# A change to a kernel

A Trainium2 kernel in raw Bass. Each change is traced through the code before it is run; then its result is given, and at the end why.

## The inputs

From the reference program:

~~~python
kernel_name = 'mk_adj_resnorm_d1_adj_r2_4d28b4'
_drawn_inputs = setup_inputs
def setup_inputs(seed: int=0):
    np.random.seed(seed)
    _w = jnp.asarray
    def _rec_inputs():
        import jax
        import jax.numpy as jnp
        _gk = jax.random.key(seed)
        x = -0.0002928 + 1 * jax.random.normal(jax.random.fold_in(_gk, 1), (8, 1024, 256), jnp.float32)
        _a = jax.random.bernoulli(jax.random.fold_in(_gk, 2), 0.0078125, (8, 1024, 1024))
        adj = _a
        return (x, adj)
    x, adj = _rec_inputs()
    def _L0_gnn_setup():
        import jax, jax.numpy as jnp
        import numpy as np
        QUERY_DIM = 256
        HEADS = 4
        DIM_HEAD = 64
        INNER = HEADS * DIM_HEAD
        B, N = (4, 1024)
        key = jax.random.key(seed)
        ks = jax.random.split(key, 6)
        s = 1.0 / np.sqrt(QUERY_DIM)
        x = jax.random.normal(ks[0], (B, N, QUERY_DIM), dtype=jnp.float32)
        adjacency_mask = jax.random.randint(ks[1], (B, N, N), 0, 2) > 0
        Wq = jax.random.normal(ks[2], (QUERY_DIM, INNER), dtype=jnp.float32) * s
        Wk = jax.random.normal(ks[3], (QUERY_DIM, INNER), dtype=jnp.float32) * s
        Wv = jax.random.normal(ks[4], (QUERY_DIM, INNER), dtype=jnp.float32) * s
        Wo = jax.random.normal(ks[5], (INNER, QUERY_DIM), dtype=jnp.float32) * (1.0 / np.sqrt(INNER))
        bo = jnp.zeros((QUERY_DIM,), dtype=jnp.float32)
        return {'x': x, 'adjacency_mask': adjacency_mask, 'Wq': Wq, 'Wk': Wk, 'Wv': Wv, 'Wo': Wo, 'bo': bo}
    _L0_gnn_all = _L0_gnn_setup()
    _L0_gnn_in = {k: v for k, v in _L0_gnn_all.items() if k in ('Wq', 'Wk', 'Wv', 'Wo', 'bo')}
    del _L0_gnn_all
    return {'x': x, 'adj': adj, 'L0_gnn_Wq': _L0_gnn_in['Wq'], 'L0_gnn_Wk': _L0_gnn_in['Wk'], 'L0_gnn_Wv': _L0_gnn_in['Wv'], 'L0_gnn_Wo': _L0_gnn_in['Wo'], 'L0_gnn_bo': _L0_gnn_in['bo']}
def setup_inputs(seed=0):
    import zlib
    import numpy as np
    out = dict(_drawn_inputs(seed))
    spreads = {'L0_gnn_bo': (0.0, 0.1)}
    factors = {}
    for name, (base, spread) in spreads.items():
        noise = np.random.default_rng([zlib.crc32(name.encode()), seed]).standard_normal(out[name].shape)
        drawn = base * np.exp(spread * noise) if base else spread * noise
        out[name] = jnp.asarray(drawn.astype(out[name].dtype))
    for name, factor in factors.items():
        out[name] = (out[name] * factor).astype(out[name].dtype)
    return out
~~~

## The kernel

This version passes the check below. Parts that the changes do not touch are left out, as marked.

~~~python
from contextlib import ExitStack
import concourse.bass as bass
from concourse import mybir
F32 = mybir.dt.float32
F32R = mybir.dt.float32r
BF16 = mybir.dt.bfloat16
U8 = mybir.dt.uint8
ALU = mybir.AluOpType
ACT = mybir.ActivationFunctionType
AX_X = mybir.AxisListType.X
P = 128
HALF = 512
COLUMNS = (slice(0, 64), slice(64, 128))
BIG = 2.0 ** 80
BATCHES = 8
EPS = 1e-5
def phase_order(pp, first=False, last=False):
    extra = {
        0: {0: [("prj", 0)], 1: [("prj", 1)], 2: [("v", 3), ("split", 0)], 3: [("prj", 2)], 4: [("prj", 3)], 5: [("o", 0)],
            6: [("o", 1), ("conv", 0)], 7: [("o", 2)]},
        1: {0: [("prj", 0), ("split", 1)], 1: [("o", 3), ("conv", 1)], 2: [("prj", 1)], 3: [("prj", 2), ("dev", 0), ("conv", 2)],
            4: [("prj", 3), ("dev", 1)], 5: [("v", 0), ("scale", 0)], 6: [("v", 1), ("scale", 2), ("scale", 4)],
            7: [("v", 2), ("scale", 6), ("conv", 3)]},
    }[pp]
    after = {0: {6: [("st", 0)]}, 1: {1: [("st", 1), ("st", 2)], 2: [("agg", 0)], 3: [("st", 3)], 4: [("agg", 1)]}}[pp]
    if first:
        extra = {0: [("v", 3), ("conv", 3)], 1: [("prj", 0), ("split_w", 0)], 2: [("prj", 1)], 3: [("prj", 2)],
                 4: [("prj", 3), ("split", 0)], 6: [("conv", 0)]}
        after = {}
    if last and pp == 1:
        extra = {0: [("o", 3)], 2: [("dev", 0), ("dev", 1)], 4: [("scale", 0), ("scale", 2)], 5: [("scale", 4), ("scale", 6)]}
        after = {1: [("st", 1), ("st", 2)], 2: [("st", 3), ("agg", 0), ("agg", 1)]}
    blocks = []
    for n in range(8):
        order = [("mt", 0)] if first and n == 0 else []
        attention = [("att", n - 1)] if n else [("att_before", 7)]
        if last and pp == 1 and n == 7:
            order += [("s", (n, 0)), ("s", (n, 1)), ("norm_own", 0)] + attention
        elif n % 4 == 3:
            order += [("max", (n, 0)), ("max", (n, 1))] + attention + [("s", (n, 0)), ("s", (n, 1)), ("mt", n // 4 + 1)]
        else:
            order += [("max", (n, 0)), ("s", (n, 0)), ("s", (n, 1)), ("max", (n, 1))]
            if n % 4 == 0:
                order.append(("norm", n // 4))
            order += attention
        if n % 4 == 0:
            order.append(("raw", 0 if n else 1))
        order += after.get(n, [])
        if n % 4 == 1:
            order.append(("l", 0 if n > 4 else 1))
        order += extra.get(n, [])
        blocks.append(order)
    return blocks
ORDERS = [phase_order(0), phase_order(1)]
FIRST_ORDER = phase_order(0, first=True)
LAST_ORDERS = [phase_order(0, last=True), phase_order(1, last=True)]
def blocks_of(b, pp):
    if b == pp == 0:
        return FIRST_ORDER
    return (LAST_ORDERS if b == BATCHES - 1 else ORDERS)[pp]
def steps_of(b, pp):
    return [step for block in blocks_of(b, pp) for step in block]
PROLOGUE = [("prj", 0), ("prj", 1), ("max", (4, 0)), ("keep", 0), ("keep", 1), ("conv", 1), ("max", (5, 0)), ("prj", 2), ("keep", 2), ("max", (6, 0)),
            ("max", (7, 0)), ("prj", 3), ("keep", 3), ("max", (4, 1)), ("max", (5, 1)), ("conv", 2), ("v", 0), ("max", (6, 1)),
            ("v", 1), ("max", (7, 1)), ("v", 2)]
FIRST_MAXIMA = [(n - 4, a) for kind, (n, a) in [step for step in PROLOGUE if step[0] == "max"]]
UNITS = ((0, 0), (1, 0), (1, 1), (0, 1))
BANKS_OF = {"s": 2, "max": 2, "prj": 1, "mt": 1, "v": 1, "o": 1, "l": 1, "norm": 1, "norm_own": 1}
class BankRing:
    def __init__(self, banks):
        self.banks, self.n, self.held = banks, 0, [None] * len(banks)
    def skip(self, kind):
        self.n += BANKS_OF.get(kind, 0)
    def take(self, kind, idx, b, pp):
        got = []
        for part in range(BANKS_OF[kind]):
            k = self.n % len(self.banks)
            got.append((self.banks[k], self.held[k]))
            self.held[k] = (kind, (*idx, part) if BANKS_OF[kind] == 2 else idx, b, pp)
            self.n += 1
        return got
def masked_attention_residual_norm(nc, xt, x, adj, adjt, wq, wk, wv, wo, bo, out):
    B, N, D = x.shape
    H = 4
    DH = D // H
    PAIRS = H // 2
    T = N // P
    KT = D // P
    SCALE = DH ** -0.5
    RING = 4
    WARM = 9
    assert B == BATCHES and T == 8 and KT == 2 and DH == 64 and PAIRS == 2 and N == 2 * HALF
    xt_v = xt.rearrange("b (k p) n -> b p k n", p=P)
    x_v = x.rearrange("b (t p) d -> b p t d", p=P)
    out_v = out.rearrange("b (t p) d -> b p t d", p=P)
    adj_v = adj.rearrange("b (c t p) n -> b c p t n", p=P, t=2)
    adjt_v = adjt.rearrange("b (c t p) n -> b c p t n", p=P, t=2)
    w_v = [w.rearrange("(k p) n -> p k n", p=P) for w in (wq, wk, wv, wo)]
    with ExitStack() as ctx:
        def sb(name, shape, dt=F32):
            return ctx.enter_context(nc.sbuf_tensor(name, shape, dt))
        def psum(name, shape):
            return ctx.enter_context(nc.psum_tensor(name, shape, F32))
        def sem(name):
            return ctx.enter_context(nc.semaphore(name))
        w_sb = [sb(f"w{n}", [P, KT, D]) for n in ("q", "k", "v", "o")]
        bias_row = sb("bias_row", [P, D])
        ident = sb("ident", [P, P])
        ones = sb("ones", [P, DH])
        eps = sb("eps", [P, 1])
        two = sb("two", [P, 1])
        sel = sb("sel", [P, P], F32R)
        sel_col = sb("sel_col", [P, 1])
        sel_t = sb("sel_t", [P, T // 2])
        place = sb("place", [P, T // 2])
        place_t = sb("place_t", [P, T // 2, 2])
        mrow = sb("mrow", [P, HALF], F32R)
        xt_sb = sb("xt_sb", [P, KT, N])
        x_parts = [sb(f"x_{part}", [P, KT, N], F32R) for part in ("hi", "lo")]
        w_parts = [[sb(f"w{n}_{part}", [P, KT, D], F32R) for part in ("hi", "lo")] for n in ("q", "k", "v")]
        adj_u8 = [sb(f"adj_u8_{i}", [P, 2, N], U8) for i in range(3)]
        mask_n = sb("mask_n", [P, T, N], BF16)
        mask_t = sb("mask_t", [P, T, N], U8)
        staged = [sb(f"staged{i}", [P, 4, N], F32R) for i in range(2)]
        hi = [[t[:, 0], t[:, 2]] for t in staged]
        lo = [[t[:, 1], t[:, 3]] for t in staged]
        plain = sb("plain", [P, 2, N])
        v_sb = sb("v_sb", [P, T, D])
        probs = [sb(f"probs{i}", [P, 2, 2, HALF]) for i in range(RING)]
        psums = sb("psums", [P, 2, 2, HALF])
        raw = sb("raw", [P, 2, HALF])
        ot = sb("ot", [P, PAIRS, N])
        sums = sb("sums", [P, N])
        rsum = sb("rsum", [P, N])
        y = sb("y", [P, T, D])
        mx = sb("mx", [P, T, 2, 2])
        m = sb("m", [P, P])
        stats = sb("stats", [P, T, 6])
        mv = sb("mv", [P, T, 2])
        near = sb("near", [P, T])
        var = sb("var", [P, T])
        newton_t = sb("newton_t", [P, T])
        rstd = sb("rstd", [P, T])
        shift = sb("shift", [P, T])
        all_banks = [psum(f"ps{i}", [P, HALF]) for i in range(7)]
        ot_ps = psum("ot_ps", [P, HALF])
        names = ("wq_in wk_in wv_in wo_in bias_in xt_first wq2_in wk2_in xt0_in xt1_in adj_in0 adj_in1 adj_in2 mask0_in mask1_in mask2_in mask3_in x0_in x1_in out0_st out1_st w_pool "
                 "ident_set const_set sel_set st_full pv_done ot_out max_full mt_full prj_full prj_out v_full l_full o_full "
                 "masked max_red m_done mrow_done lo_done n_done half_done l_copied r_near newton weighed y_sum y_stat y_aggr "
                 "pair_done xh_done xl_done wh_done wl_done y_rstd y_tail tail_done y_done p_ready hi_done v_ready conv near_done sum_done xb_done")
        S = {n: sem(n) for n in names.split()}
        w_in = [S["wq_in"], S["wk_in"], S["wv_in"], S["wo_in"]]
        xt_in = [S["xt0_in"], S["xt1_in"]]
        adj_in = [S[f"adj_in{i}"] for i in range(3)]
        mask_in = [S[f"mask{c}_in"] for c in range(4)]
        x_in, out_st = [S["x0_in"], S["x1_in"]], [S["out0_st"], S["out1_st"]]
        def n_unit(s, n, a, h):
            return s * 32 + (4 * n + 2 * a + h + 1)
        def n_tile(s, n):
            return s * T + (n + 1)
        def n_max(s, i, a, h):
            if s == 0 and i < T // 2:
                return 2 * FIRST_MAXIMA.index((i, a)) + h + 1
            return s * 32 + (4 * i + 2 * a + h + 1)
        def n_half(s, f):
            return s * 2 + (f + 1)
        def n_sum(s, n):
            return s * 14 + (n // 4) * 7 + (n % 4) * 2 + 1
        def n_prj(s, k):
            return s * 4 + (k + 1)
        def n_four(b, c):
            return b * 4 + (c + 1)
        def max_of(s, n):
            return s + n // 4, (n + 4) % T
        def block_before(s, n):
            return (s, n - RING) if n >= RING else (s - 1, n - RING + T)
        def bank_free(kind, idx, b, pp):
            s = b * 2 + pp
            if kind == "s":
                return S["p_ready"], n_unit(s, *idx)
            if kind == "max":
                n, a, h = idx
                return S["max_red"], n_max(*max_of(s, n), a, h)
            if kind == "mt":
                return S["mrow_done"], n_half(s, idx)
            if kind == "prj":
                return S["prj_out"], n_prj(s + 1, idx)
            if kind == "v":
                return S["v_ready"], n_four(b + 1 if pp else b, idx)
            if kind == "l":
                return S["l_copied"], n_half(s - idx, idx)
            if kind == "norm":
                return S["n_done"], n_half(s - 1, idx)
            if kind == "norm_own":
                return S["n_done"], n_half(s, idx)
            return S["y_sum"], n_four(b - 1, idx)
        def present(kind, idx, pp, first, last):
            if kind == "prj":
                return not last or pp == 0
            if kind == "mt":
                return not (last and pp == 1 and idx == 2)
            if kind == "max":
                return not (last and pp == 1 and idx[0] >= T // 2)
            if kind == "v":
                return not (last and pp == 1)
            if kind in ("att_before", "norm") or kind in ("l", "raw") and idx == 1:
                return not (first and pp == 0)
            if kind == "split":
                return not last
            if kind in ("o", "st", "agg", "dev", "scale"):
                return not first
            return True
        def drive(body):
            for b in range(B):
                body(b, b % 2, b == 0, b == B - 1)
        block = ctx.enter_context(nc.Block())
        @block.sync
        def _(sp):
            def load_adj(b, c):
                n = n_four(b, c) - 1
                if n >= 3:
                    sp.wait_ge(S["conv"], n - 2)
                sp.dma_start(adj_u8[n % 3][:], adj_v[b, c]).then_inc(adj_in[n % 3], 16)
            def load_mask(b, c):
                if b > 0:
                    sp.wait_ge(S["masked"], n_unit(b * 2 - 1, 4 + c, 1, 1))
                sp.dma_start(mask_t[:, 2 * c:2 * c + 2], adjt_v[b, c]).then_inc(mask_in[c], 16)
            def load_xt(b, f):
                if b == 1:
                    sp.wait_ge(S["prj_full"], n_prj(1, 2 * f + 1))
                    sp.wait_ge(S["v_full"], n_four(0, 2 * f + 1))
                elif b > 1:
                    sp.wait_ge(S["xl_done"], n_half(b - 2, f))
                fs = slice(f * HALF, (f + 1) * HALF)
                sp.dma_start(xt_sb[:, :, fs], xt_v[b][:, :, fs]).then_inc(xt_in[f], 16)
            def store(b, f):
                sp.wait_ge(S["y_done"], b * T + (T // 2) * (f + 1))
                h = slice(f * T // 2, (f + 1) * T // 2)
                sp.dma_start(out_v[b][:, h], y[:, h]).then_inc(out_st[f], 16)
            def load_x(b, f):
                if b > 0:
                    store(b - 1, f)
                    sp.wait_ge(out_st[f], b * 16)
                h = slice(f * T // 2, (f + 1) * T // 2)
                sp.dma_start(y[:, h], x_v[b][:, h]).then_inc(x_in[f], 16)
            def body(b, par, first, last):
                if first:
                    load_xt(1, 1)
                if not last:
                    for c in range(1 if first else 0, 3):
                        load_adj(b + 1, c)
                if b + 2 < B:
                    load_xt(b + 2, 0)
                if not last:
                    load_adj(b + 1, 3)
                if b + 2 < B:
                    load_xt(b + 2, 1)
                if not last:
                    load_mask(b + 1, 0)
                load_x(b, 0)
                if not last:
                    load_mask(b + 1, 1)
                    load_mask(b + 1, 2)
                    load_mask(b + 1, 3)
                load_x(b, 1)
            sp.dma_start(xt_sb[:, 0, 0:HALF], xt_v[0][:, 0, 0:HALF]).then_inc(S["xt_first"], 16)
            sp.dma_start(xt_sb[:, 1, 0:HALF], xt_v[0][:, 1, 0:HALF]).then_inc(xt_in[0], 16)
            load_adj(0, 0)
            load_xt(0, 1)
            load_adj(0, 1)
            load_adj(0, 2)
            for n, late in enumerate(("wq2_in", "wk2_in")):
                sp.dma_start(w_sb[n][:, :, P:D], w_v[n][:, :, P:D]).then_inc(S[late], 16)
            sp.dma_start(w_sb[2][:], w_v[2]).then_inc(w_in[2], 16)
            sp.dma_start(w_sb[3][:], w_v[3]).then_inc(w_in[3], 16)
            sp.dma_start(bias_row[:], bo.rearrange("(a d) -> a d", a=1).to_broadcast([P, D])).then_inc(S["bias_in"], 16)
            for c in range(2):
                load_mask(0, c)
            load_adj(0, 3)
            for c in range(2, 4):
# ... lines 281 to 294 left out
        def _(pe):
            ring = BankRing(all_banks)
            def take(kind, idx, b, pp):
                banks = []
                for bank, before in ring.take(kind, idx, b, pp):
                    if before is not None:
                        pe.wait_ge(*bank_free(*before))
                    banks.append(bank)
                return banks
# ... lines 304 to 318 left out
            def attend_tile(s, n, a):
                pp, j, f = s % 2, 2 * (n % 4) + a, n // 4
                if j == 0 and s + f > 0:
                    pe.wait_ge(S["ot_out"], n_half(s, f) - 1)
                if a == 0 and pp == 0 and f == 0:
                    pe.wait_ge(S["v_ready"], n_four(s // 2, n))
                pe.wait_ge(S["p_ready"], n_unit(s, n, a, 1))
                for h in range(2):
                    c = (pp * 2 + h) * DH
                    last = nc.tensor.matmul(ot_ps[h * DH:(h + 1) * DH], v_sb[:, j, c:c + DH], probs[n % RING][:, h, a],
                                            start=(j == 0), stop=(j == T - 1))
                return last
            def attend(s, n):
                attend_tile(s, n, 0)
                attend_tile(s, n, 1).then_inc(S["pv_done"], 1)
            def maxima(s, i, a, banks):
                r = s % 2
                if i == 0:
                    pe.wait_ge(S["hi_done"], n_prj(s, 1 + a))
                if i == T // 2:
                    pe.wait_ge(S["hi_done"], n_prj(s, 3))
                for h in range(2):
                    own = slice(h * DH, (h + 1) * DH)
                    nc.tensor.matmul(banks[h][:], hi[r][0][own, i * P:(i + 1) * P], hi[r][1][own, a * HALF:(a + 1) * HALF],
                                     start=True, stop=True).then_inc(S["max_full"], 1)
            def rows(s, f, bank):
                pe.wait_ge(S["m_done"], n_half(s, f) * 2)
                nc.tensor.matmul(bank[:, 0:P], m[:], ident[:], start=True, stop=True).then_inc(S["mt_full"], 1)
            def first_project(pp, k, bank, late=None):
                which, f = UNITS[k]
                for kt in range(KT):
                    if kt and late is not None:
                        pe.wait_ge(late, 16)
                    for half in COLUMNS:
                        last = nc.tensor.matmul(bank[half], w_sb[which][:, kt, pp * P + half.start:pp * P + half.stop],
                                                xt_sb[:, kt, f * HALF:(f + 1) * HALF], start=(kt == 0), stop=(kt == KT - 1))
                last.then_inc(S["prj_full"], 1)
# ... lines 356 to 368 left out
            def values(c, bank):
                xh, xl = x_parts
                wh, wl = w_parts[2]
                terms = ((xh, wh), (xh, wl), (xl, wh))
                for t in range(2):
                    j = 2 * c + t
                    for n, (tokens, weights) in enumerate(terms):
                        for kt in range(KT):
                            last = nc.tensor.matmul(bank[:, t * D:(t + 1) * D], tokens[:, kt, j * P:(j + 1) * P], weights[:, kt, :],
                                                    start=(n == kt == 0), stop=(n == 2 and kt == KT - 1))
                last.then_inc(S["v_full"], 1)
            def first_values(c, bank):
                for t in range(2):
                    j = 2 * c + t
                    for kt in range(KT):
                        for half in COLUMNS:
                            last = nc.tensor.matmul(bank[half, t * D:(t + 1) * D], xt_sb[:, kt, j * P + half.start:j * P + half.stop],
                                                    w_sb[2][:, kt, :], start=(kt == 0), stop=(kt == KT - 1))
                last.then_inc(S["v_full"], 1)
            def row_sums(s, f, bank):
                pe.wait_ge(S["sum_done"], n_sum(s, 4 * f + 3))
                for h in range(2):
                    last = nc.tensor.matmul(bank[h * DH:(h + 1) * DH, :], ones[:], psums[:, h, f], start=True, stop=True)
                last.then_inc(S["l_full"], 1)
            def output(c, bank):
                for t in range(2):
                    i = 2 * c + t
                    for kt in range(KT):
                        for half in COLUMNS:
                            last = nc.tensor.matmul(bank[half, t * D:(t + 1) * D], ot[:, kt, i * P + half.start:i * P + half.stop],
                                                    w_sb[3][:, kt, :], start=(kt == 0), stop=(kt == KT - 1))
                last.then_inc(S["o_full"], 1)
            def body(b, par, first, last):
                for pp in range(2):
                    s = b * 2 + pp
                    for kind, idx in steps_of(b, pp):
                        if not present(kind, idx, pp, first, last):
                            ring.skip(kind)
                            continue
                        if kind == "att":
                            attend(s, idx)
                        elif kind == "att_before":
                            attend(s - 1, idx)
                        if kind not in BANKS_OF:
                            continue
                        if kind in ("norm", "norm_own"):
# ... lines 415 to 423 left out
                        elif kind == "mt":
                            rows(s, idx, banks[0])
                        elif kind == "prj" and first and pp == 0:
                            if idx < 2:
                                pe.wait_ge(S[("wq2_in", "wk2_in")[idx]], 16)
                            first_project(1, idx, banks[0])
                        elif kind == "prj":
                            project((s + 1) // 2, (pp + 1) % 2, idx, banks[0])
                        elif kind == "v" and first and pp == 0:
# ... lines 433 to 444 left out
            for kind, idx in PROLOGUE:
                if kind in ("conv", "keep"):
                    continue
                banks = take(kind, idx, -1, 1)
                if kind == "prj":
                    if idx == 1:
                        pe.wait_ge(S["wk_in"], 16)
# ... lines 452 to 467 left out
            def add_sums(part, start=False, stop=False):
                for c in range(2):
                    for h in range(2):
                        last = nc.tensor.matmul(sums_at[c][h * DH:(h + 1) * DH], ones[:], part[:, h, c * HALF // 2:(c + 1) * HALF // 2],
                                                start=start, stop=stop)
                    if stop:
                        last.then_inc(S["l_full"], 1)
# ... lines 475 to 492 left out
        def _(dve):
            ring = BankRing(all_banks)
            def mask(s, n, a, banks):
                j, f = 2 * (n % 4) + a, n // 4
                if s % 2 == 0 and f == 0 and a == 0:
                    dve.wait_ge(mask_in[n], 16 * (s // 2 + 1))
                for h in range(2):
                    dve.wait_ge(S["st_full"], n_unit(s, n, a, h))
                    nc.vector.scalar_tensor_tensor(out=banks[h][:], in0=mask_t[:, j, f * HALF:(f + 1) * HALF], scalar=-1.0, in1=banks[h][:],
                                                   op0=ALU.add, op1=ALU.add).then_inc(S["masked"], 1)
            def sum_pair():
                both = probs[6 % RING]
                dve.wait_ge(S["l_full"], n_half(2 * B - 1, 0))
                nc.vector.tensor_tensor(out=psums[:, :, 0], in0=both[:, :, 0], in1=both[:, :, 1], op=ALU.add).then_inc(S["pair_done"], 1)
# ... lines 507 to 522 left out
            def rows(s, f, bank):
                dve.wait_ge(S["mt_full"], n_half(s, f))
                rows = slice(0, DH + T)
                nc.vector.tensor_tensor(out=mrow[rows].rearrange("p (t q) -> p t q", q=P),
                                        in0=bank[rows, 0:P].rearrange("p (a q) -> p a q", a=1).to_broadcast([DH + T, T // 2, P]),
                                        in1=place[rows].to_broadcast([DH + T, T // 2, P]),
                                        op=ALU.mult).then_inc(S["mrow_done"], 1)
            def normalise(s, f, bank):
                if s >= 2:
                    dve.wait_ge(S["o_full"], n_four(s // 2 - 1, 2 * f + 1))
                dve.wait_ge(S["weighed"], n_half(s, f))
                dve.wait_ge(S["newton"], n_half(s, f) * 2)
                nc.vector.tensor_tensor(out=ot[:, s % 2, f * HALF:(f + 1) * HALF], in0=bank[:], in1=raw[:, f], op=ALU.mult).then_inc(S["n_done"], 1)
            def residual(b, c, bank):
                dve.wait_ge(S["xb_done"], b * 2 + c // 2 + 1)
                dve.wait_ge(S["o_full"], n_four(b, c))
                ys = y[:, 2 * c:2 * c + 2, :]
                nc.vector.tensor_tensor(out=ys, in0=bank[:].rearrange("p (t d) -> p t d", t=2), in1=ys,
                                        op=ALU.add).then_inc(S["y_sum"], 1)
            def statistics(b, c):
                dve.wait_ge(S["y_sum"], n_four(b, c))
                for t in range(2 * c, 2 * c + 2):
                    nc.vector.bn_stats(stats[:, t, :], y[:, t, :]).then_inc(S["y_stat"], 1)
            def aggregate(b, tiles):
                dve.wait_ge(S["y_stat"], b * T + tiles.stop)
                for t in range(T)[tiles]:
                    nc.vector.bn_aggr(mv[:, t, :], stats[:, t, :]).then_inc(S["y_aggr"], 1)
            def finish(tiles, count):
                def link(n):
                    dve.wait_ge(S["y_tail"], count * 4 + n)
                v, r, t = var[:, tiles], near[:, tiles], newton_t[:, tiles]
                nc.vector.tensor_scalar(v, mv[:, tiles, 1], EPS, None, ALU.add).then_inc(S["y_tail"], 1)
                dve.wait_ge(S["near_done"], 4 * B + 2 * count)
                nc.vector.tensor_tensor(out=t, in0=r, in1=r, op=ALU.mult).then_inc(S["y_tail"], 1)
                link(2)
                nc.vector.scalar_tensor_tensor(out=t, in0=t, scalar=-0.5, in1=v, op0=ALU.mult, op1=ALU.mult).then_inc(S["y_tail"], 1)
                link(3)
                nc.vector.scalar_tensor_tensor(out=rstd[:, tiles], in0=t, scalar=1.5, in1=r, op0=ALU.add, op1=ALU.mult).then_inc(S["y_tail"], 1)
                link(4)
            def scale(tiles):
                for t in range(T)[tiles]:
                    nc.vector.tensor_scalar(y[:, t, :], y[:, t, :], mv[:, t, 0:1], rstd[:, t:t + 1],
                                            ALU.subtract, ALU.mult).then_inc(S["tail_done"], 1)
            def body(b, par, first, last):
                for pp in range(2):
                    s = b * 2 + pp
                    for kind, idx in steps_of(b, pp):
                        if not present(kind, idx, pp, first, last):
                            ring.skip(kind)
                            continue
                        banks = [bank for bank, _ in ring.take(kind, idx, b, pp)] if kind in BANKS_OF else []
                        if kind == "s":
                            mask(s, *idx, banks)
# ... lines 576 to 602 left out
            for kind, idx in PROLOGUE:
                if kind not in BANKS_OF:
                    continue
                banks = [bank for bank, _ in ring.take(kind, idx, -1, 1)]
# ... lines 607 to 635 left out
        def _(act):
            ring = BankRing(all_banks)
            def convert(b, c):
                n = n_four(b, c) - 1
                act.wait_ge(adj_in[n % 3], 16 * (n // 3 + 1))
                if b > 0:
                    act.wait_ge(S["max_red"], n_max(b * 2 - 1, 2 * c + 1, 1, 1))
                nc.scalar.activation(mask_n[:, 2 * c:2 * c + 2, :], adj_u8[n % 3][:], ACT.Copy, bias=-1.0, scale=1.0).then_inc(S["conv"], 1)
            def exp(s, n, a, banks):
                if a == 0 and s * T + n >= RING:
                    before = block_before(s, n)
                    act.wait_ge(S["pv_done"], n_tile(*before))
                    act.wait_ge(S["sum_done"], n_sum(*before))
                for h in range(2):
                    act.wait_ge(S["masked"], n_unit(s, n, a, h))
                    nc.scalar.activation(probs[n % RING][:, h, a], banks[h][:], ACT.Exp, scale=SCALE * BIG).then_inc(S["p_ready"], 1)
            def split_tokens(b, f):
                fs = slice(f * HALF, (f + 1) * HALF)
                act.wait_ge(xt_in[f], 16 * b + 16)
                if b > 1:
                    act.wait_ge(S["prj_full"], n_prj(b * 2 - 1, 2 * f + 1))
                    act.wait_ge(S["v_full"], n_four(b - 1, 2 * f + 1))
                nc.scalar.copy(x_parts[0][:, :, fs], xt_sb[:, :, fs]).then_inc(S["xh_done"], 1)
            def split_weights():
                for n, late in enumerate(("wq2_in", "wk2_in", "wv_in")):
                    act.wait_ge(S[late], 16)
                    nc.scalar.copy(w_parts[n][0][:], w_sb[n][:]).then_inc(S["wh_done"], 1)
            def complement(count, queries, place):
                act.wait_ge(S["newton"], count * 2 - 1)
                nc.scalar.activation(place, sums[:, queries], ACT.Identity, bias=two[:, 0:1], scale=-1.0).then_inc(S["newton"], 1)
            def near_reciprocal(count, queries):
                nc.scalar.activation(rsum[:, queries], sums[:, queries], ACT.Ln).then_inc(S["r_near"], 1)
                act.wait_ge(S["r_near"], count * 2 - 1)
                nc.scalar.activation(rsum[:, queries], rsum[:, queries], ACT.Exp, scale=-1.0).then_inc(S["r_near"], 1)
            def high_part(s, k, bank):
                which, f = UNITS[k]
                act.wait_ge(S["prj_full"], n_prj(s, k))
                nc.scalar.activation(hi[s % 2][which][:, f * HALF:(f + 1) * HALF], bank[:], ACT.Copy,
                                     scale=1.0 if which else 1.0 / BIG).then_inc(S["hi_done"], 1)
            def rounded_part(s, k):
                which, f = UNITS[k]
                fs = slice(f * HALF, (f + 1) * HALF)
                act.wait_ge(S["prj_out"], n_prj(s, k))
                nc.scalar.copy(hi[s % 2][which][:, fs], plain[:, which, fs]).then_inc(S["hi_done"], 1)
            def whole_part(s, k, bank):
                which, f = UNITS[k]
                act.wait_ge(S["prj_full"], n_prj(s, k))
                if s > 0:
                    act.wait_ge(S["lo_done"], n_prj(s - 1, k))
                nc.scalar.activation(plain[:, which, f * HALF:(f + 1) * HALF], bank[:], ACT.Copy,
                                     scale=1.0 if which else 1.0 / BIG).then_inc(S["prj_out"], 1)
            def values(b, c, bank):
                act.wait_ge(S["v_full"], n_four(b, c))
                if b > 0:
                    act.wait_ge(S["pv_done"], n_tile(b * 2 - 1, 4 + c))
                nc.scalar.copy(v_sb[:, 2 * c:2 * c + 2, :], bank[:].rearrange("p (t d) -> p t d", t=2)).then_inc(S["v_ready"], 1)
            def attention(s, f):
                act.wait_ge(S["pv_done"], n_tile(s, 4 * f + 3))
                if s > 0:
                    act.wait_ge(S["n_done"], n_half(s - 1, f))
                nc.scalar.copy(raw[:, f], ot_ps[:]).then_inc(S["ot_out"], 1)
            def row_sums(s, f, bank):
                fs = slice(f * HALF, (f + 1) * HALF)
                act.wait_ge(S["l_full"], n_half(s, f))
                if s > 0:
                    act.wait_ge(S["n_done"], n_half(s - 1, f))
                nc.scalar.copy(sums[:, fs], bank[:]).then_inc(S["l_copied"], 1)
                act.wait_ge(S["l_copied"], n_half(s, f))
                near_reciprocal(n_half(s, f), fs)
            def deviation(b, tiles, count):
                act.wait_ge(S["y_aggr"], b * T + tiles.stop)
                nc.scalar.activation(near[:, tiles], mv[:, tiles, 1], ACT.Ln, bias=eps[:, 0:1], scale=1.0).then_inc(S["near_done"], 1)
                act.wait_ge(S["near_done"], count * 2 - 1)
                nc.scalar.activation(near[:, tiles], near[:, tiles], ACT.Exp, scale=-0.5).then_inc(S["near_done"], 1)
            def scale(b, tiles):
                if tiles.start % 4 == 0:
                    act.wait_ge(S["y_rstd"], n_half(b, tiles.start // 4) * 7)
                for t in range(T)[tiles]:
                    nc.scalar.activation(y[:, t, :], y[:, t, :], ACT.Identity, bias=shift[:, t:t + 1],
                                         scale=rstd[:, t:t + 1]).then_inc(S["y_done"], 1)
            def body(b, par, first, last):
                for pp in range(2):
                    s = b * 2 + pp
                    for kind, idx in steps_of(b, pp):
                        if kind == "conv":
                            if first and (pp, idx) == (0, 3):
                                convert(0, idx)
                            elif not last:
                                convert(b + 1, idx)
                            continue
                        if not present(kind, idx, pp, first, last):
                            ring.skip(kind)
                            continue
                        taken = ring.take(kind, idx, b, pp) if kind in BANKS_OF else []
                        banks = [bank for bank, _ in taken]
                        if kind == "split_w":
# ... lines 732 to 739 left out
                        elif kind == "raw":
                            attention(s - idx, idx)
                        elif kind == "prj":
                            whole_part(s + 1, idx, banks[0])
                            rounded_part(s + 1, idx)
# ... lines 745 to 758 left out
            for kind, idx in PROLOGUE:
# ... lines 760 to 765 left out
                banks = [bank for bank, _ in ring.take(kind, idx, -1, 1)]
                if kind == "prj":
                    kept[idx] = banks[0]
                    high_part(0, idx, banks[0])
# ... lines 770 to 786 left out
        def _(pool):
# ... lines 788 to 796 left out
            def ratio(count, queries):
                l, r = sums[:, queries], rsum[:, queries]
                pool.wait_ge(S["r_near"], count * 2)
                nc.gpsimd.tensor_tensor(out=l, in0=l, in1=r, op=ALU.mult).then_inc(S["newton"], 1)
            def weigh(s, f):
                pool.wait_ge(S["ot_out"], n_half(s, f))
                nc.gpsimd.tensor_tensor(out=raw[:, f], in0=raw[:, f], in1=rsum[:, f * HALF:(f + 1) * HALF], op=ALU.mult).then_inc(S["weighed"], 1)
            def exact(count, queries):
                l, r = sums[:, queries], rsum[:, queries]
                pool.wait_ge(S["newton"], count * 2)
                nc.gpsimd.tensor_tensor(out=r, in0=r, in1=l, op=ALU.mult).then_inc(S["weighed"], 1)
            def low_tokens(b, f):
                fs = slice(f * HALF, (f + 1) * HALF)
                pool.wait_ge(S["xh_done"], n_half(b - 1, f))
                nc.gpsimd.tensor_tensor(out=x_parts[1][:, :, fs], in0=xt_sb[:, :, fs], in1=x_parts[0][:, :, fs].bitcast(F32),
                                        op=ALU.subtract).then_inc(S["xl_done"], 1)
            def low_weights():
                for n in range(3):
                    pool.wait_ge(S["wh_done"], n + 1)
                    nc.gpsimd.tensor_tensor(out=w_parts[n][1][:], in0=w_sb[n][:], in1=w_parts[n][0][:].bitcast(F32),
                                            op=ALU.subtract).then_inc(S["wl_done"], 1)
            def low_part(s, k):
                (which, f) = UNITS[k]
                fs = slice(f * HALF, (f + 1) * HALF)
                pool.wait_ge(S["hi_done"], n_prj(s, k))
                pool.wait_ge(S["prj_out"], n_prj(s, k))
                nc.gpsimd.tensor_tensor(out=lo[s % 2][which][:, fs], in0=plain[:, which, fs], in1=hi[s % 2][which][:, fs].bitcast(F32),
                                        op=ALU.subtract).then_inc(S["lo_done"], 1)
            def sum_tile(s, n, a):
                f, both = n // 4, probs[n % RING]
                pool.wait_ge(S["p_ready"], n_unit(s, n, a, 1))
                if n % 4 == 0:
                    if a == 0:
                        return
                    if s > 0:
                        pool.wait_ge(S["l_full"], n_half(s - 1, f))
                    nc.gpsimd.tensor_tensor(out=psums[:, :, f], in0=both[:, :, 0], in1=both[:, :, 1], op=ALU.add).then_inc(S["sum_done"], 1)
                    return
                pool.wait_ge(S["sum_done"], n_sum(s, n - 1) + a)
                nc.gpsimd.tensor_tensor(out=psums[:, :, f], in0=psums[:, :, f], in1=both[:, :, a], op=ALU.add).then_inc(S["sum_done"], 1)
            def add_bias(b, f):
                h = slice(f * T // 2, (f + 1) * T // 2)
                pool.wait_ge([S["x0_in"], S["x1_in"]][f], b * 16 + 16)
                nc.gpsimd.tensor_tensor(out=y[:, h], in0=y[:, h], in1=bias_row[:].rearrange("p (a d) -> p a d", a=1).to_broadcast([P, T // 2, D]),
                                        op=ALU.add).then_inc(S["xb_done"], 1)
            def deviation(b, f):
                h, count = slice(f * T // 2, (f + 1) * T // 2), n_half(b, f)
                def link(n):
                    pool.wait_ge(S["y_rstd"], (count - 1) * 7 + n)
# ... lines 846 to 858 left out
            def body(b, par, first, last):
                for pp in range(2):
                    s = b * 2 + pp
                    for n, block in enumerate(blocks_of(b, pp)):
                        if (pp, n) == (1, 3 if last else 4) and not first:
                            deviation(b - 1, 0)
                        if (pp, n) == (1, 3 if last else 5) and not first:
                            deviation(b - 1, 1)
                        summed = not (last and pp == 1 and n > 5)
                        f = 0 if n > 4 else 1
                        queries = slice(f * HALF, (f + 1) * HALF)
# ... lines 870 to 875 left out
                        for kind, idx in block:
                            if not present(kind, idx, pp, first, last):
                                continue
                            if kind == "prj":
                                low_part(s + 1, idx)
                            elif kind == "split":
# ... lines 882 to 884 left out
                        if n % 4 == 2 and s - f >= 0:
                            weigh(s - f, f)
                        if (pp, n) == (0, 3) and not first:
                            add_bias(b - 1, 1)
                        if (pp, n) == (1, 6 if last else 7):
# ... lines 890 to 892 left out
            for kind, idx in PROLOGUE:
                if kind == "prj":
                    low_part(0, idx)
            pool.wait_ge(S["bias_in"], 16)
# ... lines 897 to 901 left out
_OUT = ((8, 1024, 256), "float32")
def kernel(x, adj, L0_gnn_Wq, L0_gnn_Wk, L0_gnn_Wv, L0_gnn_Wo, L0_gnn_bo):
# ... lines 904 to 914 left out
    for name, a in sent.items():
        a = _np.ascontiguousarray(a)
        arrays[f"in_{name}_dram"] = a
        args.append(nc.dram_tensor(f"in_{name}_dram", a.shape, _mybir.dt.from_np(a.dtype), kind="ExternalInput").ap())
    args.append(nc.dram_tensor("out_0_dram", _OUT[0], _mybir.dt.from_np(_np.dtype(_OUT[1])), kind="ExternalOutput").ap())
# ... lines 920 to 923 left out
~~~

## The check

Each version is built for the chip and then run in the instruction-level simulator with its race detector on. The run must end, and the outputs must be finite and agree with the reference within bounds. A version can fail by a data race, a semaphore race, a deadlock, NaN or inf, wrong values, a read of memory that it has not written, or a refusal by the build. The simulator fills memory that was never written with NaN and refuses most reads of bytes that still belong to an earlier tile.

## Change 1, to the kernel above

~~~diff
--- before.py
+++ after.py
@@ -65,19 +65,23 @@
             ("v", 1), ("max", (7, 1)), ("v", 2)]
 FIRST_MAXIMA = [(n - 4, a) for kind, (n, a) in [step for step in PROLOGUE if step[0] == "max"]]
 UNITS = ((0, 0), (1, 0), (1, 1), (0, 1))
+ITEMS = ("prj", "v", "o")
 BANKS_OF = {"s": 2, "max": 2, "prj": 1, "mt": 1, "v": 1, "o": 1, "l": 1, "norm": 1, "norm_own": 1}
 class BankRing:
     def __init__(self, banks):
         self.banks, self.n, self.held = banks, 0, [None] * len(banks)
     def skip(self, kind):
-        self.n += BANKS_OF.get(kind, 0)
+        if kind not in ITEMS:
+            self.n += BANKS_OF.get(kind, 0)
     def take(self, kind, idx, b, pp):
-        got = []
+        got, turn = [], len(self.banks) - 1
         for part in range(BANKS_OF[kind]):
-            k = self.n % len(self.banks)
+            k = turn
+            if kind not in ITEMS:
+                k = self.n % turn
+                self.n += 1
             got.append((self.banks[k], self.held[k]))
             self.held[k] = (kind, (*idx, part) if BANKS_OF[kind] == 2 else idx, b, pp)
-            self.n += 1
         return got
 def masked_attention_residual_norm(nc, xt, x, adj, adjt, wq, wk, wv, wo, bo, out):
     B, N, D = x.shape
~~~

### Trace

1. The diff, hunk by hunk.
   - `ITEMS = ("prj", "v", "o")` is a new module constant.
   - `BankRing.skip` no longer advances `n` for those three kinds.
   - `BankRing.take` sets `turn = len(self.banks) - 1`, which is 6. Items always get `k = 6`, that is `ps6`. All other kinds rotate over `ps0`..`ps5`. `self.n` advances only for non-items.
   - `held[k]` is still written for every take. Matmul shapes, semaphores and their counts are untouched. Only bank choice and the waits derived from `held` change.

2. Do all engines still agree on banks? PE, DVE and ACT each build `BankRing(all_banks)` and walk the same `PROLOGUE` and `steps_of`, calling `take` or `skip`. Both methods test the kind alone. `n` therefore stays equal across the engines at each step, and `k = 6` does not depend on `n`. Each consumer reads the bank that PE wrote. No mismatch shows in the printed lines.

3. Pairs on the six-bank ring. The prologue's first `max` takes `n = 0, 1`, giving `ps0, ps1`; the second takes `ps2, ps3`, the third `ps4, ps5`. The fourth, `("max", (7, 0))`, returns to `ps0, ps1`, where `held` names `("max", (4,0,part), -1, 1)`. PE then waits `max_red` against `n_max(*max_of(-1,4),0,h)`. `max_of` gives `(0, 0)`, and `FIRST_MAXIMA.index((0,0)) = 0`, so the values are 1 and 2. Those are the DVE reductions of the first `max`, which stands earlier in every engine's order. This reuse is guarded and does not by itself form a cycle.

4. Items in the prologue, first trip on PE. `("prj", 0)`: `k = 6`, `held[6]` is None, so no wait. `held[6]` becomes `("prj", 0, -1, 1)`. The bank's projection ends in `prj_full` = 1.

5. Second trip on PE. `("prj", 1)`: `k = 6` again, and `before` is `("prj", 0, -1, 1)`. PE's `take` runs `pe.wait_ge(*bank_free(*before))`. There `s = -1*2 + 1 = -1`, and the prj branch returns `S["prj_out"], n_prj(0, 0)`, which is 1. PE must see `prj_out >= 1` before it issues the second projection. In the earlier version this step took `ps1` with `held` None and had no wait.

6. Who raises `prj_out` to 1? The printed increment is in `whole_part`, on ACT: `nc.scalar.activation(plain[...], bank[:], ...).then_inc(S["prj_out"], 1)`. When does ACT issue it in the prologue? At `("prj", idx)` the printed lines are `kept[idx] = banks[0]` and `high_part(0, idx, banks[0])`. `high_part` increments only `hi_done`. The bank is stored in `kept` for the later `("keep", idx)` step, where the whole part is taken. The keep branch itself falls in the left-out lines 760 to 765; its place in `PROLOGUE` is printed: `("prj", 0), ("prj", 1), ("max", (4, 0)), ("keep", 0), ("keep", 1)`.

7. ACT's walk by hand.
   - `("prj", 0)`: waits `prj_full >= n_prj(0,0) = 1`, met; `hi_done` = 1.
   - `("prj", 1)`: `high_part(0, 1)` runs `act.wait_ge(S["prj_full"], n_prj(0, 1))`, which is 2.
   - `("keep", 0)`: only now would `prj_out` become 1.

   `prj_full` = 2 comes from PE's second projection. That projection waits `prj_out >= 1`, which sits behind ACT's wait for `prj_full >= 2`. The cycle is closed: PE waits on ACT's keep 0, and ACT stands at high part 1 waiting on PE. The Trainium skill's ScalarE queue is strict FIFO, so keep 0 cannot overtake.

8. Could another engine break the cycle? DVE handles `max` in the prologue; the printed code gives it no prj work, and its first `max` needs PE's later matmuls. Pool's `low_part(0, 0)` waits `hi_done >= 1` and then `prj_out >= 1`, so it joins the waiters and increments only `lo_done`. The left-out tails of the prologue loops could not sensibly release the bank earlier, since `kept` exists to hold it past the next `prj`.

9. Remaining places, briefly. In the steady body `whole_part` and `rounded_part` directly follow each `prj`, so a single item bank only serialises there: `prj` 1 waits for the copy of `prj` 0, which ACT issues without needing `prj` 1. A bank that held a `v` item is released by `v_ready` and one that held an `o` item by `y_sum`, each produced by its own step. Bank sharing is ordered by `held`, so no PSUM race or overwritten data appears on this path. The tail's bank use in the left-out lines is never reached.

10. Weighing. The prologue cycle of steps 5 to 7 arises in the first two projections, on every schedule, before any output is stored. No wrong value or race can be met earlier, because PE stops in front of its second projection. An unseen part is the keep branch, whose position and purpose are fixed by printed lines. The forecast is a deadlock.

Verdict before the run: it deadlocks (chance of passing: 3 in 100).

### Result

The version deadlocked.

~~~text
DeadlockException: Deadlock detected!
simulate(): machine quiescent with 26 timeline(s) still parked — deadlock:
  core 0 I-11568: parked on SemWait { wait: SyncWait { sync_type: semaphore, id: 131, ant_name: Some("prj_out"), wait_mode: sem_ge_imm, wait_value: Some(1), wait_reg: None }, receive_overhead_ns: 35 }
  core 0 I-299: parked on SemWait { wait: SyncWait { sync_type: semaphore, id: 131, ant_name: Some("prj_out"), wait_mode: sem_ge_imm, wait_value: Some(1), wait_reg: None }, receive_overhead_ns: 12 }
  core 0 I-6414: parked on SemWait { wait: SyncWait { sync_type: semaphore, id: 128, ant_name: Some("max_full"), wait_mode: sem_ge_imm, wait_value: Some(1), wait_reg: None }, receive_overhead_ns: 7 }
[cut]
~~~

## Trying a fix

Steps 5 to 7 found this cycle: the `prj_out` waits for 1 are theirs, and DVE's `max_full` wait for 1 lies behind them; the message is cut. The repair is to release `ps6` before projection 1, so `("keep", 0)` moves ahead of it; keeps 2 and 3 already fit.

~~~diff
--- before.py
+++ after.py
@@ -61,5 +61,5 @@
 def steps_of(b, pp):
     return [step for block in blocks_of(b, pp) for step in block]
-PROLOGUE = [("prj", 0), ("prj", 1), ("max", (4, 0)), ("keep", 0), ("keep", 1), ("conv", 1), ("max", (5, 0)), ("prj", 2), ("keep", 2), ("max", (6, 0)),
+PROLOGUE = [("prj", 0), ("keep", 0), ("prj", 1), ("max", (4, 0)), ("keep", 1), ("conv", 1), ("max", (5, 0)), ("prj", 2), ("keep", 2), ("max", (6, 0)),
             ("max", (7, 0)), ("prj", 3), ("keep", 3), ("max", (4, 1)), ("max", (5, 1)), ("conv", 2), ("v", 0), ("max", (6, 1)),
             ("v", 1), ("max", (7, 1)), ("v", 2)]
~~~

ACT now raises `prj_out` to 1 before it waits for `prj_full` at 2, so PE can issue projection 1. Keep 1 then frees the bank for projection 2, and `kept[0]` is already stored. The counts and the order of the maxima stay the same. The body places at most one item in a block, each consumed at its own step. The remaining risk is the left-out tail, whose bank use may still assume a seven-bank ring; a pass is likelier than not. Chance of passing: 77 in 100.

The patched version passed the check.

The run confirms that the reordered prologue breaks the cycle; the patched version was not run on a chip. The fault is cured and the separate item bank kept. With one item bank, projection 1 can no longer run before ACT's whole-part copy of unit 0. Of the two `prj_out` waits in the message, steps 5 to 7 account for PE's only; the other is likely Pool's in `low_part(0, 0)`, which step 8 named. Calling the `max_full` wait DVE's, and saying what keep 0 raises, rests on left-out lines, so both are likely. The pass also ends the forecast's doubt about the left-out tail for this check.

## Why change 1 failed

The deciding rule is in the code: semaphore waits on in-order streams must not form a cycle. The Trainium skill's page on debugging hangs names an unsatisfiable set of semaphore waits as a usual cause of a hang, so a chip would be expected to hang too (not run). Before the change, units 0 and 1 had `ps0` and `ps1`, and `("max", (6, 0))` reused both after keeps 0 and 1.

The trace in hindsight. The forecast was right, and by the real cause. Steps 5 to 7 decided it. The recount of step 3 holds.

Step 6 rested on left-out lines for the keep branch, and step 8 leaned on a guess in "could not sensibly release the bank earlier". The failing message and the pass after moving `("keep", 0)` bear out both in effect. Step 9's view that one item bank only serialises the steady body is supported by the patched version, which keeps that arrangement there. The trace named no second fault, and the run showed none.

To carry over. When a change narrows a ring of PSUM banks, replay the prologue separately: if the consumer holds one bank past its wait for the next producer result, either those two results need different banks or the release must move ahead of that wait. The reuse wait must be met by work that stands earlier in the consumer's order than its wait for the result that reuses the bank.
